# A change to a kernel

A Trainium2 kernel in Tile for eight cores. Each change is traced through the code before it is run; then its result is given, and at the end why.

## The inputs

From the reference program:

~~~python
kernel_name = 'mk_seq_postln_d1_jaxref_r4_9e5422'
~~~

The reference program's inputs, by name, type and shape, before any split over the cores:

~~~text
L0_attn_x: bfloat16 [4, 1024, 512]
L0_attn_Wq_sem: bfloat16 [512, 512]
L0_attn_Wk_sem: bfloat16 [512, 128]
L0_attn_Wq_geo: bfloat16 [512, 512]
L0_attn_Wk_geo: bfloat16 [512, 128]
L0_attn_Wv: bfloat16 [512, 256]
L0_attn_Wo: bfloat16 [1024, 512]
L0_attn_logit_scale: bfloat16 [16]
L0_ffn_SU_ug: bfloat16 [512]
L0_ffn_SU_dp: bfloat16 [2048]
L0_ffn_Wscale_ug: bfloat16 [4096]
L0_ffn_Wscale_dp: bfloat16 [512]
L0_ffn_W_up: bfloat16 [2048, 512]
L0_ffn_W_gate: bfloat16 [2048, 512]
L0_ffn_W_down: bfloat16 [512, 2048]
~~~

## The kernel

This version passes the check below. Parts that the changes do not touch are left out, as marked.

~~~python
import numpy as np
import ml_dtypes
import concourse.bass as bass
import concourse.tile as tile
from concourse import mybir
from contextlib import ExitStack
F32 = mybir.dt.float32
BF = mybir.dt.bfloat16
ACT = mybir.ActivationFunctionType
ALU = mybir.AluOpType
AX = mybir.AxisListType
ALL8 = ("core_a", "core_b", "hbm")
NEG = -1.0e9
def input_shard_spec():
    return {
        "L0_attn_x": (("core_a", "core_b"), None, None),
        "L0_ffn_W_up": (ALL8, None),
        "L0_ffn_W_gate": (ALL8, None),
        "L0_ffn_W_down": (ALL8, None),
        "L0_ffn_Wscale_dp": (ALL8,),
    }
def _bf(a):
    return np.ascontiguousarray(np.asarray(a, np.float32).astype(ml_dtypes.bfloat16))
C_ID, C_H, C_HN, C_DS, C_M4, C_M8, C_M2, C_VM, C_END = 0, 128, 256, 384, 400, 404, 412, 414, 478
T_C, T_K, T_QR, T_M, T_LM, T_END = 0, 432, 560, 1584, 1632, 2144
# ... lines 26 to 87 left out
def kernel(tc, ins, outs):
# ... lines 89 to 91 left out
    V, S, G, PE, SY = nc.vector, nc.scalar, nc.gpsimd, nc.tensor, nc.sync
    pid = SY.partition_id()
    half = SY.snap(pid % 2)
    x_in = ins["L0_attn_x"]
    with ExitStack() as es:
        cst = es.enter_context(tc.sbuf_pool(name="cst", bufs=1))
        wk2 = es.enter_context(tc.sbuf_pool(name="wk2", bufs=2))
        ovp = es.enter_context(tc.sbuf_pool(name="ovp", bufs=1))
        psf = es.enter_context(tc.psum_pool(name="psf", bufs=5))
        psl = es.enter_context(tc.psum_pool(name="psl", bufs=3))
        def ps():
            return psf.tile([128, 512], F32, name="f")
        def pl_():
            return psl.tile([128, 512], F32, name="l")
        def pt():
            return ps()[:].bitcast(BF)
        def ptl():
            return pl_()[:].bitcast(BF)
        K = 1024
        OFF = dict(
            oall=0, wqs=0, qg=8 * K, ra=12 * K, rb=14 * K, wqG=16 * K, wT=20 * K, wkv=24 * K, z=28 * K,
            hB=32 * K, om=36 * K, bf0=32 * K, bf1=36 * K,
            hA=40 * K, wds=40 * K, wus=44 * K, wgs=46 * K, selS=48 * K, selG=49 * K, selA=50 * K,
        )
        def sb(shape, dt, name):
            if name in OFF:
                return ovp.tile(shape, dt, name=name, offset=OFF[name])
            return cst.tile(shape, dt, name=name)
        const = sb([128, C_END], BF, "const")
        wus = sb([128, 2, 512], BF, "wus")
        wgs = sb([128, 2, 512], BF, "wgs")
        vec = sb([128, 16], BF, "vec")
        xa = sb([128, 8, 512], BF, "xa")
        xv = x_in[0]
        wkv = sb([128, 4, 512], BF, "wkv")
        tab = sb([128, T_END], BF, "tab")
        wqs = sb([128, 4, 2, 512], BF, "wqs")
        lsb = sb([128, 16], BF, "lsb")
        wds = sb([64, 16, 128], BF, "wds")
        abtab = sb([128, 6], F32, "abtab")
        wo = sb([128, 8, 512], BF, "wo")
        wsc = ins["L0_ffn_Wscale_ug"]
        def ldx(dst, start, n):
            SY.dma_start(out=dst, in_=xv[bass.ds(start, n * 128), :].rearrange("(j p) d -> p j d", p=128))
        def ldt(a, b):
            SY.dma_start(out=tab[:, a:b], in_=tabs["tab"][bass.ds(half, 1), :, a:b].rearrange("a p n -> p (a n)"))
        S.dma_start(out=const[:], in_=tabs["const"][:, :])
        for nm, a, b in (("L0_attn_Wk_geo", 0, 128), ("L0_attn_Wk_sem", 128, 256), ("L0_attn_Wv", 256, 512)):
            S.dma_start(out=wkv[:, :, a:b], in_=ins[nm][:, :].rearrange("(p c) n -> p c n", c=4))
        S.dma_start(out=wus[:], in_=ins["L0_ffn_W_up"][:, :].rearrange("(t p) n -> p t n", p=128))
        S.dma_start(out=wgs[:], in_=ins["L0_ffn_W_gate"][:, :].rearrange("(t p) n -> p t n", p=128))
        G.dma_start(out=vec[:, 6:10], in_=ins["L0_ffn_SU_ug"][:].rearrange("(t p) -> p t", p=128))
        G.dma_start(out=lsb[:], in_=ins["L0_attn_logit_scale"][:].partition_broadcast(128))
        G.dma_start(out=vec[0:64, 10:11], in_=ins["L0_ffn_Wscale_dp"][:].rearrange("(t p) -> p t", p=64))
        ldx(xa[:, 3:4, :], half * 128 + 768, 1)
        ldx(xa[:, 7:8, :], half * (-128) + 896, 1)
        ldx(xa[:, 0:3, :], half * 384, 3)
        for u in range(2):
            SY.dma_start(
                out=vec[:, 2 * u : 2 * u + 2], in_=wsc[bass.ds(pid * 256 + 2048 * u, 256)].rearrange("(t p) -> p t", p=128)
            )
        SY.dma_start(out=vec[:, 4:6], in_=ins["L0_ffn_SU_dp"][bass.ds(pid * 256, 256)].rearrange("(t p) -> p t", p=128))
        ldt(0, T_QR)
        ldx(xa[:, 4:7, :], half * (-384) + 384, 3)
        for i, nm in ((1, "L0_attn_Wq_geo"), (0, "L0_attn_Wq_sem")):
            SY.dma_start(out=wqs[:, :, i, :], in_=ins[nm][:, :].rearrange("(p c) n -> p c n", c=4))
        ldt(T_QR, T_END)
        SY.dma_start(out=wo[:], in_=ins["L0_attn_Wo"][:, :].rearrange("(c p) n -> p c n", p=128))
        SY.dma_start(out=abtab[:], in_=tabs["abtab"][bass.ds(half, 1), :, :].rearrange("a p n -> p (a n)"))
        SY.dma_start(out=wds[:].rearrange("p a n -> p (a n)"), in_=ins["L0_ffn_W_down"][:, :])
        warm = sb([128, 1], F32, "warm")
        V.memset(warm[:], 0.0)
        S.activation(out=warm[:], in_=warm[:], func=ACT.Exp)
        wz = sb([128, 512], BF, "wz")
        V.memset(wz[:], 0.0)
        p = ps()
        for _ in range(11):
            PE.matmul(p[:], wz[:, 0:128], wz[:], start=True, stop=True)
        ident, hp, hn = (const[:, a : a + 128] for a in (C_ID, C_H, C_HN))
        hm4, hm8, hm2 = const[:, C_M4 : C_M4 + 4], const[:, C_M8 : C_M8 + 8], const[:, C_M2 : C_M2 + 2]
        wug = [sb([128, 8, 1024], BF, f"wug{s}") for s in range(2)]
        wd = sb([128, 8, 1024], BF, "wd")
        ces = ExitStack()
        cc = ces.enter_context(
            tc.collective(replica_groups=[list(range(8))], shared_outs=[wug[0][:], wug[1][:], wd[:]], sems=3)
        )
        xT = sb([128, 4, 5, 128], BF, "xT")
        def xpose(slot, tl, eng):
            p = ptl() if slot > 2 else pt()
            for c in range(4):
                PE.transpose(p[:, 128 * c : 128 * c + 128], xa[:, tl, c::4], ident)
            src = p[:, 0:512].rearrange("p (c t) -> p c t", c=4)
            if eng is V:
                V.tensor_copy(xT[:, :, slot, :], src)
            else:
                S.copy(xT[:, :, slot, :], src)
        xpose(3, 3, V)
        xpose(4, 7, S)
        xpose(0, 0, V)
        xpose(1, 1, S)
        xpose(2, 2, V)
        kT = sb([128, 4, 2, 256], BF, "kT")
        G.memset(kT[:], 0.0)
        knA = sb([128, 8, 2, 64], BF, "knA")
        vn = sb([128, 2, 256], BF, "vn")
        pk, pv_ = pl_(), pl_()
        for i, slot in enumerate((3, 4)):
            for c in range(4):
                PE.matmul(pk[:, 256 * i : 256 * i + 256], xT[:, c, slot, :], wkv[:, c, 0:256], start=(c == 0), stop=(c == 3))
            for c in range(4):
                PE.matmul(pv_[:, 256 * i : 256 * i + 256], xT[:, c, slot, :], wkv[:, c, 256:512], start=(c == 0), stop=(c == 3))
        pk4 = pk[:].rearrange("p (i k g d) -> p i k g d", i=2, k=2, g=4)
        t1 = sb([128, 2, 4, 32], F32, "t1")
        t2 = sb([128, 2, 4, 32], F32, "t2")
# ... lines 206 to 227 left out
        for i in range(2):
            for g in range(4):
                PE.transpose(
                    p[:, g * 256 + i * 128 : g * 256 + i * 128 + 128],
                    knA[:, 4 * i + g].rearrange("p a b -> p (a b)"),
                    ident,
                )
        for s in range(2):
            r = slice(64 * s, 64 * s + 64)
            (V.tensor_copy if s else S.copy)(kT[r, :, s, :], p[r, :].rearrange("p (g n) -> p g n", g=4))
        wsu = sb([128, 2], F32, "wsu")
        V.tensor_tensor(out=wsu[:], in0=vec[:, 0:2], in1=vec[:, 4:6], op=ALU.mult)
        sug = sb([128, 4], F32, "sug")
        V.tensor_scalar(out=sug[:], in0=vec[:, 6:10], scalar1=float(512.0**-0.5), scalar2=None, op0=ALU.mult)
        diag = sb([128, 4, 128], BF, "diag")
        for t in range(2):
            V.tensor_scalar(out=diag[:, t], in0=ident, scalar1=wsu[:, t : t + 1], scalar2=None, op0=ALU.mult)
            V.tensor_scalar(out=diag[:, 2 + t], in0=ident, scalar1=vec[:, 2 + t : 3 + t], scalar2=None, op0=ALU.mult)
        wT = sb([128, 4, 2, 2, 128], BF, "wT")
        for c in range(4):
            p = ps()
            for s in range(2):
                for u in range(2):
                    r = 2 * s + u
                    PE.matmul(
                        p[:, 128 * r : 128 * r + 128], (wgs if u else wus)[:, s, 128 * c : 128 * c + 128], diag[:, 2 * u + s], start=True, stop=True
                    )
            dst = wT[:, c].rearrange("p s u n -> p (s u n)")
            if c % 2:
                S.copy(dst, p[:])
            else:
                V.tensor_copy(dst, p[:])
        def had_mm(s):
            r = []
            for co2 in range(2):
                p = ps()
                r.append(p)
                for k in range(2):
                    co = 2 * co2 + k
                    for ci in range(4):
                        hm = hn if bin(ci & co).count("1") % 2 else hp
                        PE.matmul(
                            p[:, 256 * k : 256 * k + 256],
                            hm,
                            wT[:, ci, s].rearrange("p u n -> p (u n)"),
                            start=(ci == 0),
                            stop=(ci == 3),
                        )
            return r
        def had_evac(s, ps_, eng):
            wugm = sb([128, 4, 256], BF, f"wugm{s}")
            for co in range(4):
                src = ps_[co // 2][:, 256 * (co % 2) : 256 * (co % 2) + 256]
                if eng[co] is S:
                    S.activation(out=wugm[:, co, :], in_=src, func=ACT.Copy, scale=sug[:, co : co + 1])
                else:
                    V.tensor_scalar(out=wugm[:, co, :], in0=src, scalar1=sug[:, co : co + 1], scalar2=None, op0=ALU.mult)
            cc.remote_dma_broadcast_einops(
                wug[s][:], wugm[:].rearrange("p c n -> p (c n)"), remote_sem=cc.sems[s], repeat="R p f -> S p R f"
            )
        had_evac(0, had_mm(0), (V, S, V, S))
        selS = sb([128, 4, 4, 32], BF, "selS")
        idg = ident.rearrange("p (g d) -> p g d", g=4)
        G.tensor_copy(selS[:], idg.unsqueeze(2).to_broadcast([128, 4, 4, 32]))
        selG = sb([128, 2, 2, 2, 4, 16], BF, "selG")
        for ch in range(2):
            for s in range(2):
                src = idg[:, 2 * ch : 2 * ch + 2, 16 * s : 16 * s + 16]
                G.tensor_copy(selG[:, ch, s], src.unsqueeze(2).to_broadcast([128, 2, 4, 16]))
        selA = sb([128, 4, 64], BF, "selA")
        G.memset(selA[:], 0.0)
        G.tensor_copy(selA[:, :, 0:32], idg)
        selB = sb([128, 2, 8, 64], BF, "selB")
        G.memset(selB[:], 0.0)
        for s in range(2):
            G.tensor_copy(selB[:, s, :, 32 + 16 * s : 48 + 16 * s], ident.rearrange("p (h d) -> p h d", h=8))
        lsc = sb([128, 16], F32, "lsc")
        S.activation(out=lsc[:], in_=lsb[:], func=ACT.Exp)
        V.tensor_scalar(out=lsc[:], in0=lsc[:], scalar1=float(1.0 / np.sqrt(32.0)), scalar2=None, op0=ALU.mult)
        def head_scale(mask, n, name):
            tmp = sb([128, 16 // n, n], F32, name + "t")
            V.tensor_tensor(
                out=tmp[:],
                in0=lsc[:].rearrange("p (a n) -> p a n", n=n),
                in1=mask.unsqueeze(1).to_broadcast([128, 16 // n, n]),
                op=ALU.mult,
            )
            r = sb([128, 16 // n], F32, name)
            V.tensor_reduce(out=r[:], in_=tmp[:], axis=AX.X, op=ALU.add)
            return r
        sc4, sc8 = head_scale(hm4, 4, "sc4"), head_scale(hm8, 8, "sc8")
        z = sb([128, 4, 432], BF, "z")
        for c in range(4):
# ... lines 321 to 325 left out
            PE.matmul(p[:, 396:432], xa[:, 7, c::4], tab[:, 396:432], start=False, stop=True)
            S.copy(z[:, c], p[:, 0:432])
        zb = z[:, :, 0:396].rearrange("p c (n k) -> p c n k", k=33)
        def zmean(c, n):
            return z[:, c, 32 : 32 + 33 * (n - 1) + 1 : 33]
        wkx = sb([128, 4, 4, 2, 16], BF, "wkx")
        wkg = wkv[:, :, 0:128].rearrange("p c (g s d) -> p c g s d", g=4, s=2)
        G.tensor_scalar(out=wkx[:, :, :, 0], in0=wkg[:, :, :, 1], scalar1=-1.0, scalar2=None, op0=ALU.mult)
        G.tensor_copy(wkx[:, :, :, 1], wkg[:, :, :, 0])
        pg = ps()
        pgv = pg[:, 0:192].rearrange("p (n f) -> p n f", f=16)
        for c in range(4):
            PE.matmul(pgv, wkv[:, c, 0:128], zb[:, c, :, 0:16], start=(c == 0), stop=False)
        for c in range(4):
            PE.matmul(pgv, wkx[:, c].rearrange("p g s d -> p (g s d)"), zb[:, c, :, 16:32], start=False, stop=(c == 3))
        pm = ps()
        for c in range(4):
            PE.matmul(pm[:, 0:12], wkv[:, c, 128:256], zmean(c, 12), start=(c == 0), stop=(c == 3))
        for g in range(4):
            for c in range(4):
                for s in range(2):
                    PE.matmul(
                        pm[64 * s : 64 * s + 64, 16 + 16 * g : 16 + 16 * g + 13],
                        wkv[:, c, 256 + 64 * g : 320 + 64 * g],
                        zmean(c, 13),
                        start=False,
                        stop=(c == 3),
                        skip_group_check=True,
                    )
        gsel = sb([128, 12, 16], F32, "gsel")
        V.tensor_tensor(out=gsel[:], in0=pgv, in1=const[:, C_DS : C_DS + 16].unsqueeze(1).to_broadcast([128, 12, 16]), op=ALU.mult)
# ... lines 357 to 364 left out
        for ch in range(2):
# ... lines 366 to 380 left out
        for jj in range(2):
# ... lines 382 to 386 left out
            )
        wqG = sb([128, 4, 2, 2, 8, 16], BF, "wqG")
        for ch in range(2):
            for s in range(2):
                V.tensor_copy(
                    wqG[:, :, ch, s],
                    wqs[:, :, 1, 256 * ch : 256 * ch + 256].rearrange("p c (h s d) -> p s c h d", h=8, s=2)[:, s],
                )
        xo = xT[:, :, 0:4, :].rearrange("p c t n -> p c (t n)")
        qg = sb([128, 2, 2, 512], BF, "qg")
        qr = sb([128, 2, 2, 512], BF, "qr")
        ra = sb([128, 2, 512], BF, "ra")
        rb = sb([128, 2, 512], BF, "rb")
        cosb, sinb = tab[:, T_QR : T_QR + 512], tab[:, T_QR + 512 : T_QR + 1024]
        for ch in range(2):
# ... lines 402 to 406 left out
            G.tensor_tensor(out=qr[:, 0, ch], in0=qg[:, 0, ch], in1=cosb, op=ALU.mult)
            V.tensor_tensor(out=qr[:, 1, ch], in0=qg[:, 0, ch], in1=sinb, op=ALU.mult)
            V.tensor_tensor(out=rb[:, ch], in0=qg[:, 1, ch], in1=cosb, op=ALU.mult)
            V.tensor_tensor(out=ra[:, ch], in0=qg[:, 1, ch], in1=sinb, op=ALU.mult)
            V.tensor_tensor(out=qr[:, 1, ch], in0=qr[:, 1, ch], in1=rb[:, ch], op=ALU.add)
            V.tensor_tensor(out=qr[:, 0, ch], in0=qr[:, 0, ch], in1=ra[:, ch], op=ALU.subtract)
        qS = sb([128, 4, 512], BF, "qS")
        for g in range(4):
            p = ps()
            for c in range(4):
                PE.matmul(p[:], wqs[:, c, 0, 128 * g : 128 * g + 128], xo[:, c], start=(c == 0), stop=(c == 3))
            S.activation(out=qS[:, g, :], in_=p[:], func=ACT.Copy, scale=sc4[:, g : g + 1])
        vwo = sb([104, 2, 512], BF, "vwo")
        qL = sb([128, 8, 128], BF, "qL")
        for b in range(2):
            p = pl_()
# ... lines 423 to 431 left out
        def mexp(t):
            return tab[:, T_M + 12 * t : T_M + 12 * t + 12].unsqueeze(1).to_broadcast([128, 16, 12])
# ... lines 434 to 437 left out
        def ln_stats(zz, sfx=""):
            st = wk2.tile([128, 6], F32, name="st" + sfx)
            V.bn_stats(st[:], zz)
            mv = wk2.tile([128, 2], F32, name="mv" + sfx)
            V.bn_aggr(mv[:], st[:])
            rs = wk2.tile([128, 1], F32, name="rs" + sfx)
            V.tensor_scalar(out=rs[:], in0=mv[:, 1:2], scalar1=1e-5, scalar2=None, op0=ALU.add)
            G.tensor_tensor(out=rs[:], in0=rs[:], in1=mhalf[:], op=ALU.pow)
            return mv, rs
        def ln_apply(dst, zz, mv, rs):
            V.tensor_scalar(out=dst, in0=zz, scalar1=mv[:, 0:1], scalar2=rs[:, 0:1], op0=ALU.subtract, op1=ALU.mult)
        def ln_apply_act(dst, zz, mv, rs):
            nb = wk2.tile([128, 1], F32, name="nb")
            V.scalar_tensor_tensor(out=nb[:], in0=mv[:, 0:1], scalar=-1.0, in1=rs[:], op0=ALU.mult, op1=ALU.mult)
            S.activation(out=dst, in_=zz, func=ACT.Identity, scale=rs[:, 0:1], bias=nb[:, 0:1])
        def x2_transpose(t, q, eng):
            for c in range(4):
                PE.transpose(q[:, 128 * c : 128 * c + 128], x2[:, t, 128 * c : 128 * c + 128], ident)
            src = q[:, 0:512].rearrange("p (c n) -> p c n", c=4)
            (eng.copy if eng is S else eng.tensor_copy)(x2T[:, :, 128 * t : 128 * t + 128], src)
# ... lines 458 to 479 left out
        nm = sb([128, 16], F32, "nm")
# ... lines 481 to 483 left out
        lp = {}
        def pair_mm(hg):
            p = lp[hg] = pl_()
            PE.matmul(p[:], qL[:, hg], kT[:, hg // 2].rearrange("p s n -> p (s n)"), start=True, stop=False)
            PE.matmul(p[:], ident, lmask, start=False, stop=True)
        def pair_max(hg):
            ml = wk2.tile([128, 2], F32, name="ml")
            V.tensor_reduce(out=ml[:], in_=lp[hg][:].rearrange("p (h n) -> p h n", h=2), axis=AX.X, op=ALU.max, negate=True)
            r = slice(2 * hg, 2 * hg + 2)
            V.tensor_tensor(out=nm[:, r], in0=nm[:, r], in1=ml[:], op=ALU.min)
        def pair_exp(hg):
            for s in range(2):
                h = 2 * hg + s
                S.activation(
                    out=pl[:, h, :], in_=lp[hg][:, 256 * s : 256 * s + 256], func=ACT.Exp, bias=nm[:, h : h + 1], accum_out=lsum[:, h : h + 1]
                )
        sdp = sb([64, 1], F32, "sdp")
        V.tensor_scalar(out=sdp[:], in0=vec[0:64, 10:11], scalar1=float(2048.0**-0.5), scalar2=None, op0=ALU.mult)
        ddp = sb([64, 64], BF, "ddp")
        V.tensor_scalar(out=ddp[:], in0=const[0:64, C_ID : C_ID + 64], scalar1=sdp[:, 0:1], scalar2=None, op0=ALU.mult)
# ... lines 504 to 506 left out
        hA = sb([128, 16, 384], BF, "hA")
        hB = sb([128, 16, 128], BF, "hB")
        order = [2 * r + s for s in range(2) for r in range(8)]
        def wsl(m, u, c):
            o = 256 * c + 128 * u
            return wug[m % 2][:, m // 2, o : o + 128]
        up = {}
        def up_mm(m):
            pgt, pu = up[m] = ps(), ps()
            for dstp, u in ((pgt, 1), (pu, 0)):
                for c in range(4):
                    PE.matmul(dstp[:, 0:384], wsl(m, u, c), x2T[:, c, 0:384], start=(c == 0), stop=(c == 3))
        def up_act(m):
            pgt, pu = up[m]
            sg = wk2.tile([128, 384], BF, name="sg")
            S.activation(out=sg[:], in_=pgt[:, 0:384], func=ACT.Silu)
            V.tensor_tensor(out=hA[:, m, :], in0=pu[:, 0:384], in1=sg[:], op=ALU.mult)
        ET = mybir.EngineType
        es.enter_context(tc.manual_schedule(engines={ET.PE, ET.DVE, ET.Activation, ET.Pool}))
        pA, pB, pL = ps(), ps(), pl_()
        pool_scores(pA[:, 0:192], 0)
        pool_scores(pA[:, 192:384], 1)
# ... lines 529 to 538 left out
        V.tensor_reduce(out=nm[:], in_=vL, axis=AX.X, op=ALU.max, negate=True)
        S.copy(smL[:], vL)
        vwo = sb([104, 2, 512], BF, "vwo")
        for a in range(2):
            p = ps()
            for j in range(4):
                PE.matmul(p[0:104, :], vbd[:, 4 * a + j].rearrange("p h n -> p (h n)"), wo[:, 4 * a + j, :], start=(j == 0), stop=(j == 3))
            S.copy(vwo[:, a, :], p[0:104, :])
        had_evac(1, had_mm(1), (S, S, S, S))
        V.tensor_reduce(out=suR[:], in_=smR[:], axis=AX.X, op=ALU.add)
        V.reciprocal(suR[:], suR[:])
        V.tensor_tensor(out=ppR[:, :, 0:12], in0=smR[:], in1=suR[:].unsqueeze(2).to_broadcast([128, 48, 12]), op=ALU.mult)
        V.tensor_scalar(
            out=ppR[:, 0:16, 0:12], in0=ppR[:, 0:16, 0:12], scalar1=abtab[:, 0:1], scalar2=abtab[:, 4:5], op0=ALU.mult, op1=ALU.add
        )
        q = pt()
        for k in range(6):
            PE.transpose(q[0:104, 128 * k : 128 * k + 128], ppR[:, 8 * k : 8 * k + 8].rearrange("p h n -> p (h n)"), ident)
        pair_max(0)
        pair_exp(0)
        V.tensor_copy(pTR[:].rearrange("p a n -> p (a n)"), q[0:104, 0:768])
        pair_mm(2)
        pair_max(1)
        pair_exp(1)
        pos = []
        for t in range(3):
            p = ps()
            pos.append(p)
            PE.matmul(p[:], ident, xa[:, t, :], start=True, stop=False)
            for a in range(2):
                PE.matmul(p[:], pTR[:, 2 * t + a, :], vwo[:, a, :], start=False, stop=(a == 1))
        ms = [ln_stats(pos[0][:], "0"), ln_stats(pos[1][:], "1")]
        ln_apply_act(x2[:, 0, :], pos[0][:], *ms[0])
        ms.append(ln_stats(pos[2][:], "2"))
        ln_apply_act(x2[:, 1, :], pos[1][:], *ms[1])
        pair_mm(3)
        x2_transpose(0, pt(), V)
        ln_apply_act(x2[:, 2, :], pos[2][:], *ms[2])
        pair_max(2)
        pair_exp(2)
        x2_transpose(1, pt(), V)
        pair_mm(4)
        pair_max(3)
        pair_exp(3)
        x2_transpose(2, pt(), V)
        pair_mm(5)
        pair_max(4)
        pair_exp(4)
        cc.wait_inc(cc.sems[0], 16, acquire=[wug[0][:]])
        up_mm(order[0])
        pair_mm(6)
        pair_max(5)
        pair_exp(5)
        pair_mm(7)
        up_mm(order[1])
        pair_max(6)
        pair_exp(6)
        pair_max(7)
        pair_exp(7)
        exL = sb([128, 16, 12], F32, "exL")
        G.tensor_tensor(out=smL[:], in0=smL[:], in1=nm[:].unsqueeze(2).to_broadcast([128, 16, 12]), op=ALU.add)
        S.activation(out=exL[:], in_=smL[:], func=ACT.Exp)
        up_act(order[0])
        su = sb([128, 16], F32, "su")
        V.tensor_reduce(out=su[:], in_=exL[:], axis=AX.X, op=ALU.add)
        V.tensor_tensor(out=su[:], in0=su[:], in1=lsum[:], op=ALU.add)
        ri = sb([128, 16], F32, "ri")
        V.reciprocal(ri[:], su[:])
        G.tensor_tensor(out=ppL[:, :, 0:12], in0=exL[:], in1=ri[:].unsqueeze(2).to_broadcast([128, 16, 12]), op=ALU.mult)
        up_act(order[1])
        aT = sb([128, 8, 128], BF, "aT")
        wdT = sb([128, 16, 64], BF, "wdT")
        bf0 = sb([128, 16, 64], F32, "bf0")
        bf1 = sb([128, 16, 64], F32, "bf1")
        wdm = sb([128, 16, 64], BF, "wdm")
        def wd_transpose():
            for a in range(2):
                p = pl_()
                for m in range(8):
                    PE.matmul(p[:, 64 * m : 64 * m + 64], wds[:, 8 * a + m, :], ddp[:], start=True, stop=True)
                S.copy(wdT[:, 8 * a : 8 * a + 8, :].rearrange("p a n -> p (a n)"), p[:])
        def wd_hadamard():
            for a in range(2):
                p = pl_()
# ... lines 623 to 634 left out
            )
        def norm(g):
            for h in range(4 * g, 4 * g + 4):
                V.tensor_scalar(out=pl[:, h, :], in0=pl[:, h, :], scalar1=ri[:, h : h + 1], scalar2=None, op0=ALU.mult)
        plTs = {}
        def ptrans(g):
            q = ptl()
            qv = q[:].rearrange("p (h i n) -> p h i n", h=4, i=2)
            for h in range(4):
                for i in range(2):
                    PE.transpose(qv[:, h, i], pl[:, 4 * g + h, 128 * i : 128 * i + 128], ident)
            plTs[g] = plT = wk2.tile([128, 4, 2, 128], BF, name="plT")
            (S.copy if g % 2 else V.tensor_copy)(plT[:].rearrange("p h i n -> p (h i n)"), q[:])
        def pvmul(g):
            pa = pl_()
            for s in range(2):
                for i in range(2):
                    PE.matmul(
                        pa[64 * s : 64 * s + 64, 0:256],
                        vn[:, i, 64 * g : 64 * g + 64],
                        plTs[g][:].rearrange("p (a s) i n -> p s i a n", s=2)[:, s, i],
                        start=(i == 0),
                        stop=(i == 1),
                    )
            (V.tensor_copy if g % 2 else S.copy)(aT[:, 2 * g : 2 * g + 2, :].rearrange("p a n -> p (a n)"), pa[:, 0:256])
        pTL = sb([104, 2, 128], BF, "pTL")
        loc = {}
        def ppl_trans():
            q = ptl()
            for a in range(2):
                PE.transpose(q[0:104, 128 * a : 128 * a + 128], ppL[:, 8 * a : 8 * a + 8].rearrange("p h n -> p (h n)"), ident)
            V.tensor_copy(pTL[:].rearrange("p a n -> p (a n)"), q[0:104, 0:256])
        def out_proj():
            p = loc["p"] = pl_()
            PE.matmul(p[:], ident, xa[:, 3, :], start=True, stop=False)
            for a in range(2):
                PE.matmul(p[:], pTL[:, a, :], vwo[:, a, :], start=False, stop=False)
            for j in range(8):
                PE.matmul(p[:], aT[:, j, :], wo[:, j, :], start=False, stop=(j == 7))
        def local_ln():
            mv, rs = ln_stats(loc["p"][:], "3")
            ln_apply(x2[:, 3, :], loc["p"][:], mv, rs)
        steps = {
            2: (wd_transpose, lambda: norm(0)),
            3: (wd_hadamard, lambda: norm(1)),
            4: (lambda: ptrans(0), lambda: norm(2)),
            5: (lambda: pvmul(0), lambda: ptrans(1), lambda: norm(3)),
            6: (lambda: pvmul(1), lambda: ptrans(2)),
            7: (lambda: pvmul(2), lambda: ptrans(3)),
            8: (lambda: pvmul(3), ppl_trans),
            10: (out_proj, local_ln),
            13: (lambda: x2_transpose(3, ptl(), V),),
        }
        for k in range(2, 16):
            if k == 8:
                cc.wait_inc(cc.sems[1], 16, acquire=[wug[1][:]])
            for f in steps.get(k, ()):
                f()
            up_mm(order[k])
            up_act(order[k])
        cc.wait_inc(cc.sems[2], 16, acquire=[wd[:]])
        ces.close()
        om = sb([128, 4, 512], BF, "om")
        oall = sb([128, 4, 8, 512], BF, "oall")
        c2 = es.enter_context(
            tc.collective(replica_groups=[list(range(8))], shared_outs=[oall[:, t] for t in range(4)], sems=4)
        )
        def up_b():
            for b in range(4):
                pgt, pu = ps(), ps()
                ms = order[4 * b : 4 * b + 4]
                for dstp, u in ((pgt, 1), (pu, 0)):
                    for k, m in enumerate(ms):
                        for c in range(4):
                            PE.matmul(dstp[:, 128 * k : 128 * k + 128], wsl(m, u, c), x2T[:, c, 384:512], start=(c == 0), stop=(c == 3))
                sg = wk2.tile([128, 512], BF, name="sgB")
                S.activation(out=sg[:], in_=pgt[:], func=ACT.Silu)
                V.tensor_tensor(
                    out=hB[:, ms[0] : ms[0] + 7 : 2, :],
                    in0=pu[:].rearrange("p (k n) -> p k n", k=4),
                    in1=sg[:].rearrange("p (k n) -> p k n", k=4),
                    op=ALU.mult,
                )
        def down(t):
            p = pl_()
            if t == 3:
                PE.matmul(p[:], ident, x2[:, t, :], start=True, stop=False)
            for k, m in enumerate(order):
                lh = hA[:, m, 128 * t : 128 * t + 128] if t < 3 else hB[:, m, :]
                PE.matmul(
                    p[:].rearrange("p (r o) -> p r o", r=8),
                    lh,
                    wd[:, :, 64 * m : 64 * m + 64],
                    start=(k == 0 and t < 3),
                    stop=(k == 15),
                )
            if t < 3:
                zz = wk2.tile([128, 512], F32, name="zz")
                V.tensor_tensor(out=zz[:], in0=p[:], in1=x2[:, t, :], op=ALU.add)
                src = zz
            else:
                src = p
            mv, rs = ln_stats(src[:], "o")
            ln_apply(om[:, t, :], src[:], mv, rs)
            c2.remote_dma_broadcast_einops(oall[:, t], om[:, t, :], remote_sem=c2.sems[t], repeat="R p f -> S p R f")
            c2.wait_inc(c2.sems[t], 16, acquire=[oall[:, t]])
            ov = out[:, :, :]
            for h in range(2):
                base = 384 * h + 128 * t if t < 3 else 768 + 128 * h
                src = oall[:, t].rearrange("p (b h) d -> p h b d", h=2)[:, h]
                SY.dma_start(out=ov[:, base : base + 128, :].rearrange("b p d -> p b d"), in_=src)
        down(0)
        down(1)
        up_b()
        down(2)
        down(3)
~~~

## The check

Each version is built for the chip and then run in the instruction-level simulator with its race detector on. The run must end, and the outputs must be finite and agree with the reference within bounds. A version can fail by a data race, a semaphore race, a deadlock, NaN or inf, wrong values, a read of memory that it has not written, or a refusal by the build. The simulator fills memory that was never written with NaN and refuses most reads of bytes that still belong to an earlier tile. Tile gives a tile its slot at its first write; tiles of one tag take their slots in the order in which the code first writes them, while other ready work may be reordered; a deadlock over slots is found when the kernel is built.

## Change 1, to the kernel above

~~~diff
--- before.py
+++ after.py
@@ -109,9 +109,9 @@
             return pl_()[:].bitcast(BF)
         K = 1024
         OFF = dict(
-            oall=0, wqs=0, qg=8 * K, ra=12 * K, rb=14 * K, wqG=16 * K, wT=20 * K, wkv=24 * K, z=28 * K,
+            oall=0, wqs=0, qg=8 * K, ra=12 * K, rb=14 * K, wqG=16 * K, wT=20 * K, wkg=24 * K, wks=25 * K, wv=26 * K, z=28 * K,
             hB=32 * K, om=36 * K, bf0=32 * K, bf1=36 * K,
-            hA=40 * K, wds=40 * K, wus=44 * K, wgs=46 * K, selS=48 * K, selG=49 * K, selA=50 * K,
+            hA=40 * K, wus=44 * K, wgs=46 * K, selS=48 * K, selG=49 * K, selA=50 * K,
         )
         def sb(shape, dt, name):
             if name in OFF:
@@ -123,9 +123,11 @@
         vec = sb([128, 16], BF, "vec")
         xa = sb([128, 8, 512], BF, "xa")
         xv = x_in[0]
-        wkv = sb([128, 4, 512], BF, "wkv")
+        wkg = sb([128, 4, 128], BF, "wkg")
+        wks = sb([128, 4, 128], BF, "wks")
+        wv = sb([128, 4, 256], BF, "wv")
         tab = sb([128, T_END], BF, "tab")
-        wqs = sb([128, 4, 2, 512], BF, "wqs")
+        wqs = sb([128, 2, 4, 512], BF, "wqs")
         lsb = sb([128, 16], BF, "lsb")
         wds = sb([64, 16, 128], BF, "wds")
         abtab = sb([128, 6], F32, "abtab")
@@ -135,35 +137,43 @@
             SY.dma_start(out=dst, in_=xv[bass.ds(start, n * 128), :].rearrange("(j p) d -> p j d", p=128))
         def ldt(a, b):
             SY.dma_start(out=tab[:, a:b], in_=tabs["tab"][bass.ds(half, 1), :, a:b].rearrange("a p n -> p (a n)"))
+        gpid = G.partition_id()
+        ldx(xa[:, 3:4, :], half * 128 + 768, 1)
         S.dma_start(out=const[:], in_=tabs["const"][:, :])
-        for nm, a, b in (("L0_attn_Wk_geo", 0, 128), ("L0_attn_Wk_sem", 128, 256), ("L0_attn_Wv", 256, 512)):
-            S.dma_start(out=wkv[:, :, a:b], in_=ins[nm][:, :].rearrange("(p c) n -> p c n", c=4))
-        S.dma_start(out=wus[:], in_=ins["L0_ffn_W_up"][:, :].rearrange("(t p) n -> p t n", p=128))
-        S.dma_start(out=wgs[:], in_=ins["L0_ffn_W_gate"][:, :].rearrange("(t p) n -> p t n", p=128))
-        G.dma_start(out=vec[:, 6:10], in_=ins["L0_ffn_SU_ug"][:].rearrange("(t p) -> p t", p=128))
-        G.dma_start(out=lsb[:], in_=ins["L0_attn_logit_scale"][:].partition_broadcast(128))
-        G.dma_start(out=vec[0:64, 10:11], in_=ins["L0_ffn_Wscale_dp"][:].rearrange("(t p) -> p t", p=64))
-        ldx(xa[:, 3:4, :], half * 128 + 768, 1)
+        for nm, dst in (("L0_attn_Wk_geo", wkg), ("L0_attn_Wk_sem", wks), ("L0_attn_Wv", wv)):
+            S.dma_start(out=dst[:], in_=ins[nm][:, :].rearrange("(p c) n -> p c n", c=4))
         ldx(xa[:, 7:8, :], half * (-128) + 896, 1)
         ldx(xa[:, 0:3, :], half * 384, 3)
-        for u in range(2):
-            SY.dma_start(
-                out=vec[:, 2 * u : 2 * u + 2], in_=wsc[bass.ds(pid * 256 + 2048 * u, 256)].rearrange("(t p) -> p t", p=128)
-            )
-        SY.dma_start(out=vec[:, 4:6], in_=ins["L0_ffn_SU_dp"][bass.ds(pid * 256, 256)].rearrange("(t p) -> p t", p=128))
         ldt(0, T_QR)
         ldx(xa[:, 4:7, :], half * (-384) + 384, 3)
-        for i, nm in ((1, "L0_attn_Wq_geo"), (0, "L0_attn_Wq_sem")):
-            SY.dma_start(out=wqs[:, :, i, :], in_=ins[nm][:, :].rearrange("(p c) n -> p c n", c=4))
-        ldt(T_QR, T_END)
+        G.dma_start(out=lsb[:], in_=ins["L0_attn_logit_scale"][:].partition_broadcast(128))
+        for u in range(2):
+            G.dma_start(
+                out=vec[:, 2 * u : 2 * u + 2], in_=wsc[bass.ds(gpid * 256 + 2048 * u, 256)].rearrange("(t p) -> p t", p=128)
+            )
+        G.dma_start(out=vec[:, 4:6], in_=ins["L0_ffn_SU_dp"][bass.ds(gpid * 256, 256)].rearrange("(t p) -> p t", p=128))
+        G.dma_start(out=vec[:, 6:10], in_=ins["L0_ffn_SU_ug"][:].rearrange("(t p) -> p t", p=128))
+        SY.dma_start(out=wqs[:, 1], in_=ins["L0_attn_Wq_geo"][:, :].rearrange("(p c) n -> p c n", c=4))
+        ldt(T_QR, T_LM)
+        SY.dma_start(out=wus[:], in_=ins["L0_ffn_W_up"][:, :].rearrange("(t p) n -> p t n", p=128))
+        SY.dma_start(out=wgs[:], in_=ins["L0_ffn_W_gate"][:, :].rearrange("(t p) n -> p t n", p=128))
+        SY.dma_start(out=wqs[:, 0], in_=ins["L0_attn_Wq_sem"][:, :].rearrange("(p c) n -> p c n", c=4))
+        ldt(T_LM, T_END)
         SY.dma_start(out=wo[:], in_=ins["L0_attn_Wo"][:, :].rearrange("(c p) n -> p c n", p=128))
+        SY.dma_start(out=wds[:].rearrange("p a n -> p (a n)"), in_=ins["L0_ffn_W_down"][:, :])
+        G.dma_start(out=vec[0:64, 10:11], in_=ins["L0_ffn_Wscale_dp"][:].rearrange("(t p) -> p t", p=64))
         SY.dma_start(out=abtab[:], in_=tabs["abtab"][bass.ds(half, 1), :, :].rearrange("a p n -> p (a n)"))
-        SY.dma_start(out=wds[:].rearrange("p a n -> p (a n)"), in_=ins["L0_ffn_W_down"][:, :])
         warm = sb([128, 1], F32, "warm")
         V.memset(warm[:], 0.0)
         S.activation(out=warm[:], in_=warm[:], func=ACT.Exp)
         wz = sb([128, 512], BF, "wz")
         V.memset(wz[:], 0.0)
+        kT = sb([128, 4, 2, 256], BF, "kT")
+        selA = sb([128, 4, 64], BF, "selA")
+        selB = sb([128, 2, 8, 64], BF, "selB")
+        V.memset(selA[:], 0.0)
+        V.memset(selB[:], 0.0)
+        V.memset(kT[:], 0.0)
         p = ps()
         for _ in range(11):
             PE.matmul(p[:], wz[:, 0:128], wz[:], start=True, stop=True)
@@ -175,6 +185,17 @@
         cc = ces.enter_context(
             tc.collective(replica_groups=[list(range(8))], shared_outs=[wug[0][:], wug[1][:], wd[:]], sems=3)
         )
+        selS = sb([128, 4, 4, 32], BF, "selS")
+        idg = ident.rearrange("p (g d) -> p g d", g=4)
+        G.tensor_copy(selS[:], idg.unsqueeze(2).to_broadcast([128, 4, 4, 32]))
+        selG = sb([128, 2, 2, 2, 4, 16], BF, "selG")
+        for ch in range(2):
+            for s in range(2):
+                src = idg[:, 2 * ch : 2 * ch + 2, 16 * s : 16 * s + 16]
+                G.tensor_copy(selG[:, ch, s], src.unsqueeze(2).to_broadcast([128, 2, 4, 16]))
+        G.tensor_copy(selA[:, :, 0:32], idg)
+        for s in range(2):
+            G.tensor_copy(selB[:, s, :, 32 + 16 * s : 48 + 16 * s], ident.rearrange("p (h d) -> p h d", h=8))
         xT = sb([128, 4, 5, 128], BF, "xT")
         def xpose(slot, tl, eng):
             p = ptl() if slot > 2 else pt()
@@ -190,16 +211,16 @@
         xpose(0, 0, V)
         xpose(1, 1, S)
         xpose(2, 2, V)
-        kT = sb([128, 4, 2, 256], BF, "kT")
-        G.memset(kT[:], 0.0)
         knA = sb([128, 8, 2, 64], BF, "knA")
         vn = sb([128, 2, 256], BF, "vn")
         pk, pv_ = pl_(), pl_()
         for i, slot in enumerate((3, 4)):
             for c in range(4):
-                PE.matmul(pk[:, 256 * i : 256 * i + 256], xT[:, c, slot, :], wkv[:, c, 0:256], start=(c == 0), stop=(c == 3))
+                PE.matmul(pk[:, 256 * i : 256 * i + 128], xT[:, c, slot, :], wkg[:, c], start=(c == 0), stop=(c == 3))
             for c in range(4):
-                PE.matmul(pv_[:, 256 * i : 256 * i + 256], xT[:, c, slot, :], wkv[:, c, 256:512], start=(c == 0), stop=(c == 3))
+                PE.matmul(pk[:, 256 * i + 128 : 256 * i + 256], xT[:, c, slot, :], wks[:, c], start=(c == 0), stop=(c == 3))
+            for c in range(4):
+                PE.matmul(pv_[:, 256 * i : 256 * i + 256], xT[:, c, slot, :], wv[:, c], start=(c == 0), stop=(c == 3))
         pk4 = pk[:].rearrange("p (i k g d) -> p i k g d", i=2, k=2, g=4)
         t1 = sb([128, 2, 4, 32], F32, "t1")
         t2 = sb([128, 2, 4, 32], F32, "t2")
@@ -235,72 +256,6 @@
         for s in range(2):
             r = slice(64 * s, 64 * s + 64)
             (V.tensor_copy if s else S.copy)(kT[r, :, s, :], p[r, :].rearrange("p (g n) -> p g n", g=4))
-        wsu = sb([128, 2], F32, "wsu")
-        V.tensor_tensor(out=wsu[:], in0=vec[:, 0:2], in1=vec[:, 4:6], op=ALU.mult)
-        sug = sb([128, 4], F32, "sug")
-        V.tensor_scalar(out=sug[:], in0=vec[:, 6:10], scalar1=float(512.0**-0.5), scalar2=None, op0=ALU.mult)
-        diag = sb([128, 4, 128], BF, "diag")
-        for t in range(2):
-            V.tensor_scalar(out=diag[:, t], in0=ident, scalar1=wsu[:, t : t + 1], scalar2=None, op0=ALU.mult)
-            V.tensor_scalar(out=diag[:, 2 + t], in0=ident, scalar1=vec[:, 2 + t : 3 + t], scalar2=None, op0=ALU.mult)
-        wT = sb([128, 4, 2, 2, 128], BF, "wT")
-        for c in range(4):
-            p = ps()
-            for s in range(2):
-                for u in range(2):
-                    r = 2 * s + u
-                    PE.matmul(
-                        p[:, 128 * r : 128 * r + 128], (wgs if u else wus)[:, s, 128 * c : 128 * c + 128], diag[:, 2 * u + s], start=True, stop=True
-                    )
-            dst = wT[:, c].rearrange("p s u n -> p (s u n)")
-            if c % 2:
-                S.copy(dst, p[:])
-            else:
-                V.tensor_copy(dst, p[:])
-        def had_mm(s):
-            r = []
-            for co2 in range(2):
-                p = ps()
-                r.append(p)
-                for k in range(2):
-                    co = 2 * co2 + k
-                    for ci in range(4):
-                        hm = hn if bin(ci & co).count("1") % 2 else hp
-                        PE.matmul(
-                            p[:, 256 * k : 256 * k + 256],
-                            hm,
-                            wT[:, ci, s].rearrange("p u n -> p (u n)"),
-                            start=(ci == 0),
-                            stop=(ci == 3),
-                        )
-            return r
-        def had_evac(s, ps_, eng):
-            wugm = sb([128, 4, 256], BF, f"wugm{s}")
-            for co in range(4):
-                src = ps_[co // 2][:, 256 * (co % 2) : 256 * (co % 2) + 256]
-                if eng[co] is S:
-                    S.activation(out=wugm[:, co, :], in_=src, func=ACT.Copy, scale=sug[:, co : co + 1])
-                else:
-                    V.tensor_scalar(out=wugm[:, co, :], in0=src, scalar1=sug[:, co : co + 1], scalar2=None, op0=ALU.mult)
-            cc.remote_dma_broadcast_einops(
-                wug[s][:], wugm[:].rearrange("p c n -> p (c n)"), remote_sem=cc.sems[s], repeat="R p f -> S p R f"
-            )
-        had_evac(0, had_mm(0), (V, S, V, S))
-        selS = sb([128, 4, 4, 32], BF, "selS")
-        idg = ident.rearrange("p (g d) -> p g d", g=4)
-        G.tensor_copy(selS[:], idg.unsqueeze(2).to_broadcast([128, 4, 4, 32]))
-        selG = sb([128, 2, 2, 2, 4, 16], BF, "selG")
-        for ch in range(2):
-            for s in range(2):
-                src = idg[:, 2 * ch : 2 * ch + 2, 16 * s : 16 * s + 16]
-                G.tensor_copy(selG[:, ch, s], src.unsqueeze(2).to_broadcast([128, 2, 4, 16]))
-        selA = sb([128, 4, 64], BF, "selA")
-        G.memset(selA[:], 0.0)
-        G.tensor_copy(selA[:, :, 0:32], idg)
-        selB = sb([128, 2, 8, 64], BF, "selB")
-        G.memset(selB[:], 0.0)
-        for s in range(2):
-            G.tensor_copy(selB[:, s, :, 32 + 16 * s : 48 + 16 * s], ident.rearrange("p (h d) -> p h d", h=8))
         lsc = sb([128, 16], F32, "lsc")
         S.activation(out=lsc[:], in_=lsb[:], func=ACT.Exp)
         V.tensor_scalar(out=lsc[:], in0=lsc[:], scalar1=float(1.0 / np.sqrt(32.0)), scalar2=None, op0=ALU.mult)
@@ -329,24 +284,24 @@
         def zmean(c, n):
             return z[:, c, 32 : 32 + 33 * (n - 1) + 1 : 33]
         wkx = sb([128, 4, 4, 2, 16], BF, "wkx")
-        wkg = wkv[:, :, 0:128].rearrange("p c (g s d) -> p c g s d", g=4, s=2)
-        G.tensor_scalar(out=wkx[:, :, :, 0], in0=wkg[:, :, :, 1], scalar1=-1.0, scalar2=None, op0=ALU.mult)
-        G.tensor_copy(wkx[:, :, :, 1], wkg[:, :, :, 0])
+        wkg5 = wkg[:].rearrange("p c (g s d) -> p c g s d", g=4, s=2)
+        G.tensor_scalar(out=wkx[:, :, :, 0], in0=wkg5[:, :, :, 1], scalar1=-1.0, scalar2=None, op0=ALU.mult)
+        G.tensor_copy(wkx[:, :, :, 1], wkg5[:, :, :, 0])
         pg = ps()
         pgv = pg[:, 0:192].rearrange("p (n f) -> p n f", f=16)
         for c in range(4):
-            PE.matmul(pgv, wkv[:, c, 0:128], zb[:, c, :, 0:16], start=(c == 0), stop=False)
+            PE.matmul(pgv, wkg[:, c], zb[:, c, :, 0:16], start=(c == 0), stop=False)
         for c in range(4):
             PE.matmul(pgv, wkx[:, c].rearrange("p g s d -> p (g s d)"), zb[:, c, :, 16:32], start=False, stop=(c == 3))
         pm = ps()
         for c in range(4):
-            PE.matmul(pm[:, 0:12], wkv[:, c, 128:256], zmean(c, 12), start=(c == 0), stop=(c == 3))
+            PE.matmul(pm[:, 0:12], wks[:, c], zmean(c, 12), start=(c == 0), stop=(c == 3))
         for g in range(4):
             for c in range(4):
                 for s in range(2):
                     PE.matmul(
                         pm[64 * s : 64 * s + 64, 16 + 16 * g : 16 + 16 * g + 13],
-                        wkv[:, c, 256 + 64 * g : 320 + 64 * g],
+                        wv[:, c, 64 * g : 64 * g + 64],
                         zmean(c, 13),
                         start=False,
                         stop=(c == 3),
@@ -390,7 +345,7 @@
             for s in range(2):
                 V.tensor_copy(
                     wqG[:, :, ch, s],
-                    wqs[:, :, 1, 256 * ch : 256 * ch + 256].rearrange("p c (h s d) -> p s c h d", h=8, s=2)[:, s],
+                    wqs[:, 1, :, 256 * ch : 256 * ch + 256].rearrange("p c (h s d) -> p s c h d", h=8, s=2)[:, s],
                 )
         xo = xT[:, :, 0:4, :].rearrange("p c t n -> p c (t n)")
         qg = sb([128, 2, 2, 512], BF, "qg")
@@ -410,13 +365,64 @@
             V.tensor_tensor(out=ra[:, ch], in0=qg[:, 1, ch], in1=sinb, op=ALU.mult)
             V.tensor_tensor(out=qr[:, 1, ch], in0=qr[:, 1, ch], in1=rb[:, ch], op=ALU.add)
             V.tensor_tensor(out=qr[:, 0, ch], in0=qr[:, 0, ch], in1=ra[:, ch], op=ALU.subtract)
+        wsu = sb([128, 2], F32, "wsu")
+        V.tensor_tensor(out=wsu[:], in0=vec[:, 0:2], in1=vec[:, 4:6], op=ALU.mult)
+        sug = sb([128, 4], F32, "sug")
+        V.tensor_scalar(out=sug[:], in0=vec[:, 6:10], scalar1=float(512.0**-0.5), scalar2=None, op0=ALU.mult)
+        diag = sb([128, 4, 128], BF, "diag")
+        for t in range(2):
+            V.tensor_scalar(out=diag[:, t], in0=ident, scalar1=wsu[:, t : t + 1], scalar2=None, op0=ALU.mult)
+            V.tensor_scalar(out=diag[:, 2 + t], in0=ident, scalar1=vec[:, 2 + t : 3 + t], scalar2=None, op0=ALU.mult)
+        wT = sb([128, 4, 2, 2, 128], BF, "wT")
+        for c in range(4):
+            p = ps()
+            for s in range(2):
+                for u in range(2):
+                    r = 2 * s + u
+                    PE.matmul(
+                        p[:, 128 * r : 128 * r + 128], (wgs if u else wus)[:, s, 128 * c : 128 * c + 128], diag[:, 2 * u + s], start=True, stop=True
+                    )
+            dst = wT[:, c].rearrange("p s u n -> p (s u n)")
+            if c % 2:
+                S.copy(dst, p[:])
+            else:
+                V.tensor_copy(dst, p[:])
+        def had_mm(s, co2):
+            p = ps()
+            for k in range(2):
+                co = 2 * co2 + k
+                for ci in range(4):
+                    hm = hn if bin(ci & co).count("1") % 2 else hp
+                    PE.matmul(
+                        p[:, 256 * k : 256 * k + 256],
+                        hm,
+                        wT[:, ci, s].rearrange("p u n -> p (u n)"),
+                        start=(ci == 0),
+                        stop=(ci == 3),
+                    )
+            return p
+        wugm = [sb([128, 4, 256], BF, f"wugm{s}") for s in range(2)]
+        def had_evac(s, co2, p, eng):
+            for k in range(2):
+                co = 2 * co2 + k
+                src = p[:, 256 * k : 256 * k + 256]
+                if eng[k] is S:
+                    S.activation(out=wugm[s][:, co, :], in_=src, func=ACT.Copy, scale=sug[:, co : co + 1])
+                else:
+                    V.tensor_scalar(out=wugm[s][:, co, :], in0=src, scalar1=sug[:, co : co + 1], scalar2=None, op0=ALU.mult)
+        def had_send(s):
+            cc.remote_dma_broadcast_einops(
+                wug[s][:], wugm[s][:].rearrange("p c n -> p (c n)"), remote_sem=cc.sems[s], repeat="R p f -> S p R f"
+            )
+        for co2 in range(2):
+            had_evac(0, co2, had_mm(0, co2), (V, S))
+        had_send(0)
         qS = sb([128, 4, 512], BF, "qS")
         for g in range(4):
             p = ps()
             for c in range(4):
-                PE.matmul(p[:], wqs[:, c, 0, 128 * g : 128 * g + 128], xo[:, c], start=(c == 0), stop=(c == 3))
+                PE.matmul(p[:], wqs[:, 0, c, 128 * g : 128 * g + 128], xo[:, c], start=(c == 0), stop=(c == 3))
             S.activation(out=qS[:, g, :], in_=p[:], func=ACT.Copy, scale=sc4[:, g : g + 1])
-        vwo = sb([104, 2, 512], BF, "vwo")
         qL = sb([128, 8, 128], BF, "qL")
         for b in range(2):
             p = pl_()
@@ -521,6 +527,12 @@
             sg = wk2.tile([128, 384], BF, name="sg")
             S.activation(out=sg[:], in_=pgt[:, 0:384], func=ACT.Silu)
             V.tensor_tensor(out=hA[:, m, :], in0=pu[:, 0:384], in1=sg[:], op=ALU.mult)
+        def up_tanh(m):
+            pgt, pu = up[m]
+            sg = wk2.tile([128, 384], BF, name="sg")
+            S.activation(out=sg[:], in_=pgt[:, 0:384], func=ACT.Tanh, scale=0.5)
+            V.scalar_tensor_tensor(out=sg[:], in0=sg[:], scalar=1.0, in1=pgt[:, 0:384], op0=ALU.add, op1=ALU.mult)
+            V.scalar_tensor_tensor(out=hA[:, m, :], in0=pu[:, 0:384], scalar=0.5, in1=sg[:], op0=ALU.mult, op1=ALU.mult)
         ET = mybir.EngineType
         es.enter_context(tc.manual_schedule(engines={ET.PE, ET.DVE, ET.Activation, ET.Pool}))
         pA, pB, pL = ps(), ps(), pl_()
@@ -544,7 +556,7 @@
             for j in range(4):
                 PE.matmul(p[0:104, :], vbd[:, 4 * a + j].rearrange("p h n -> p (h n)"), wo[:, 4 * a + j, :], start=(j == 0), stop=(j == 3))
             S.copy(vwo[:, a, :], p[0:104, :])
-        had_evac(1, had_mm(1), (S, S, S, S))
+        pw = [had_mm(1, 0)]
         V.tensor_reduce(out=suR[:], in_=smR[:], axis=AX.X, op=ALU.add)
         V.reciprocal(suR[:], suR[:])
         V.tensor_tensor(out=ppR[:, :, 0:12], in0=smR[:], in1=suR[:].unsqueeze(2).to_broadcast([128, 48, 12]), op=ALU.mult)
@@ -557,9 +569,8 @@
         pair_max(0)
         pair_exp(0)
         V.tensor_copy(pTR[:].rearrange("p a n -> p (a n)"), q[0:104, 0:768])
-        pair_mm(2)
+        had_evac(1, 0, pw[0], (S, S))
         pair_max(1)
-        pair_exp(1)
         pos = []
         for t in range(3):
             p = ps()
@@ -567,6 +578,9 @@
             PE.matmul(p[:], ident, xa[:, t, :], start=True, stop=False)
             for a in range(2):
                 PE.matmul(p[:], pTR[:, 2 * t + a, :], vwo[:, a, :], start=False, stop=(a == 1))
+        pair_exp(1)
+        pw.append(had_mm(1, 1))
+        pair_mm(2)
         ms = [ln_stats(pos[0][:], "0"), ln_stats(pos[1][:], "1")]
         ln_apply_act(x2[:, 0, :], pos[0][:], *ms[0])
         ms.append(ln_stats(pos[2][:], "2"))
@@ -575,6 +589,8 @@
         x2_transpose(0, pt(), V)
         ln_apply_act(x2[:, 2, :], pos[2][:], *ms[2])
         pair_max(2)
+        had_evac(1, 1, pw[1], (S, S))
+        had_send(1)
         pair_exp(2)
         x2_transpose(1, pt(), V)
         pair_mm(4)
@@ -589,23 +605,23 @@
         pair_mm(6)
         pair_max(5)
         pair_exp(5)
-        pair_mm(7)
-        up_mm(order[1])
+        up_tanh(order[0])
         pair_max(6)
         pair_exp(6)
+        up_mm(order[1])
+        pair_mm(7)
+        up_tanh(order[1])
         pair_max(7)
         pair_exp(7)
         exL = sb([128, 16, 12], F32, "exL")
         G.tensor_tensor(out=smL[:], in0=smL[:], in1=nm[:].unsqueeze(2).to_broadcast([128, 16, 12]), op=ALU.add)
         S.activation(out=exL[:], in_=smL[:], func=ACT.Exp)
-        up_act(order[0])
         su = sb([128, 16], F32, "su")
         V.tensor_reduce(out=su[:], in_=exL[:], axis=AX.X, op=ALU.add)
         V.tensor_tensor(out=su[:], in0=su[:], in1=lsum[:], op=ALU.add)
         ri = sb([128, 16], F32, "ri")
         V.reciprocal(ri[:], su[:])
         G.tensor_tensor(out=ppL[:, :, 0:12], in0=exL[:], in1=ri[:].unsqueeze(2).to_broadcast([128, 16, 12]), op=ALU.mult)
-        up_act(order[1])
         aT = sb([128, 8, 128], BF, "aT")
         wdT = sb([128, 16, 64], BF, "wdT")
         bf0 = sb([128, 16, 64], F32, "bf0")
@@ -675,14 +691,14 @@
             mv, rs = ln_stats(loc["p"][:], "3")
             ln_apply(x2[:, 3, :], loc["p"][:], mv, rs)
         steps = {
-            2: (wd_transpose, lambda: norm(0)),
-            3: (wd_hadamard, lambda: norm(1)),
-            4: (lambda: ptrans(0), lambda: norm(2)),
-            5: (lambda: pvmul(0), lambda: ptrans(1), lambda: norm(3)),
-            6: (lambda: pvmul(1), lambda: ptrans(2)),
-            7: (lambda: pvmul(2), lambda: ptrans(3)),
-            8: (lambda: pvmul(3), ppl_trans),
-            10: (out_proj, local_ln),
+            3: (wd_transpose, lambda: norm(0), lambda: norm(1)),
+            4: (wd_hadamard,),
+            5: (lambda: ptrans(0), lambda: norm(2)),
+            6: (lambda: pvmul(0), lambda: ptrans(1), lambda: norm(3)),
+            7: (lambda: pvmul(1), lambda: ptrans(2)),
+            8: (lambda: pvmul(2), lambda: ptrans(3)),
+            9: (lambda: pvmul(3), ppl_trans),
+            11: (out_proj, local_ln),
             13: (lambda: x2_transpose(3, ptl(), V),),
         }
         for k in range(2, 16):
@@ -691,7 +707,7 @@
             for f in steps.get(k, ()):
                 f()
             up_mm(order[k])
-            up_act(order[k])
+            (up_tanh if k == 2 else up_act)(order[k])
         cc.wait_inc(cc.sems[2], 16, acquire=[wd[:]])
         ces.close()
         om = sb([128, 4, 512], BF, "om")
@@ -745,6 +761,6 @@
                 SY.dma_start(out=ov[:, base : base + 128, :].rearrange("b p d -> p b d"), in_=src)
         down(0)
         down(1)
+        down(2)
         up_b()
-        down(2)
         down(3)
~~~

### Trace

1. The diff, in order.
 - `OFF`: `wkv` (24K) becomes `wkg` 24K, `wks` 25K, `wv` 26K; `wds` leaves `ovp` for `cst`.
 - Tiles: `wqs` becomes [128,2,4,512].
 - Loads: reordered; `vec` loads go to the Pool queue with `gpid`; `tab` is split at T_LM.
 - Memsets of `kT`, `selA`, `selB` go to Vector, early; the `selS`/`selG` copies move up.
 - `pk` is built from `wkg` and `wks`, `pv_` from `wv`; `pg`, `pm`, `wkx`, `wqG`, `qS` are re-indexed.
 - The `wsu`/`diag`/`wT`/`had` block moves after the rotated queries; `had_mm`/`had_evac` work per `co2`, with a separate `had_send`; an early `vwo` goes.
 - `up_tanh` is added for three `m`.
 - Manual section: had(1), `pair_mm`, `up_mm` are reordered (tags f and l).
 - `steps` shift by about one; `up_b` follows `down(2)`.

2. Overlay bytes. `wkg` is 4·128·2 = 1024 (24K–25K), `wks` 25K–26K, `wv` 2048 (26K–28K), `z` 3456 from 28K. `wT` 4096 fills 20K–24K and `wqs` 8192 fills 0–8K. No tile meets a live neighbour. `hA` is 16·384·2 = 12288, 40K–52K, covering `wus`, `wgs`, `selS`, `selG`, `selA`. The printed reads of `wus`/`wgs` end with `wT`, ahead of the manual section.

3. Does the earlier `hA` write wait on something behind it? It is now `up_tanh(order[0])`, ahead of `pair_max(6)`. With `wds` at 40K, that Vector write would wait for `wd_transpose` on PE at k=3, behind `pair_mm(7)` and `up_mm(order[2])`; the latter needs a slot that `up_tanh(order[0])` frees. That would be a cycle, but `wds` is absent from the new `OFF`, so `sb` gives it its own bytes in `cst`.

4. Does `cst` have 4096 bytes more? Printed tiles: const 956, xa 8192, tab 4288, wds 4096, wo 8192, wz 1024, wug and wd 49152, xT 5120, kT 4096, knA 2048, vn 1024, t1 and t2 2048, diag 1024, wugm 4096, selB 2048, wkx 1024, gsel 768, qr and qS 8192, vwo 2048, qL 2048, exL 768, aT/wdT/wdm 6144, pTL 512: 118908. wk2 holds 2·(768+2048+1024+2048) = 11776 plus small ones; `ovp` 53248. Together 183932. `pl`, `x2`, `x2T`, `ppR`, `smR`, `pTR`, `vbd` and others are created in omitted lines; by their use they add roughly 24 KB (`pl` 8192, `x2` and `x2T` 4096 each). That makes about 208 KB against about 212,800. The total cannot be formed exactly; an open risk.

5. New loads. `gpid * 256 + 2048 * u` at core 7, u=1 is 1792+2048 = 3840, plus 256 = 4096: the same range as with `pid`. The register belongs to the Pool queue that issues the DMA. Columns 0:2, 2:4, 4:6, 6:10 and 10:11 are all written before their reads in `wsu`, `sug`, `diag`, `sdp`. `tab`: 0–560, 560–1632, 1632–2144 leave no gap. `wus`, `wgs`, `wds` still have one load each.

6. Memsets. `selA` is zeroed by Vector, then columns 0:32 are copied by Pool: Tile orders that cross-engine overlap. `kT` is zeroed before the per-half copies, and `ident` is defined before `idg`.

7. `pk` bank. For i=0: four geo matmuls into 0:128, then four sem into 128:256; i=1 uses 256:384 and 384:512. Each start clears the bank's written-bits but not its data, as the Trainium skill's PSUM page states; each prior group has finished, so its sums stay. Column order (geo, sem) matches the `k` axis of `pk4`.

8. Re-indexing. `wqs[:, 1, :, 256*ch:...]` is [128,4,256] with p c (h s d), as before; `wqs[:, 0, c, ...]` matches the Wq_sem load. `wv[:, c, 64g:64g+64]` equals the old 256+64g columns. Lines 402 to 406 are left out; whether they index `wqs` is not shown.

9. Hadamard split. `co = 2*co2 + k`; `had_evac(0, ...)` with (V, S) gives V,S,V,S as before. All four `co` blocks of `wugm[0]` are written before `had_send(0)`. For s=1: blocks 0 and 1 after `pair_exp(0)`, blocks 2 and 3 ahead of `had_send(1)`. The wait for `sems[1]` is at k=8; every core sends before it.

10. Tag f, five slots, numbering from vwo0=1: vwo1 2, w0 3, q 4, pos0–2 5–7, w1 8, xt0–2 9–11, gt0 12, u0 13, gt1 14, u1 15, gt2 16, u2 17. w0 is freed by `had_evac(1, 0)` on Scalar, behind `pair_exp(0)` only; q by the `pTR` copy; pos0–2 by `ln_apply_act`; w1 by `had_evac(1, 1)`, whose matmuls precede `pair_mm(2)`; xt0–2 by their copies to `x2T`. At w1 at most w0 and pos0–2 are held, since pos0's matmuls read `vwo` and `pTR`; at gt0 and u0 xt0–2 are copied, since `up_mm` reads `x2T`. u2 needs gt0, freed by `up_tanh(order[0])`. Every wait points backwards.

11. Tag l, three slots. lp3 needs lp0's exp, lp5 needs lp2's, lp6 lp3's, lp7 lp4's. PE runs up_mm(0), pair_mm(6), up_mm(1), pair_mm(7); Vector runs pair_max(5), tanh(0), pair_max(6), tanh(1), pair_max(7). `pair_max(6)` needs only `pair_mm(6)`, and tanh(1) only up_mm(1). No loop.

12. Does `up_tanh` equal silu times up? sg = tanh(g/2); sg = (sg+1)·g; hA = 0.5·pu·sg = pu·g·sigmoid(g). Correct. Each `scalar_tensor_tensor` has one PSUM and one SBUF input, within the one-PSUM-input rule. The bf16 rounding of tanh costs up to about 2^-9·|g| in absolute terms, for 3 of 16 blocks and 384 columns; small before a sum and layernorm.

13. `steps`. norm 0 and 1 at k=3, ptrans(0) at 5, pvmul(0) then ptrans(1) at 6, ptrans(3) at 8 after norm(3) at 6, pvmul(3) and ppl_trans at 9, out_proj at 11, x2_transpose(3) at 13. Producers precede consumers, and `plT` never has more than two live. wd_transpose at 3 precedes wd_hadamard at 4; the latter's body is partly left out.

14. `up_b` after `down(2)`: `down(2)` reads `hA` only (t<3), `down(3)` reads `hB`, written by `up_b` before it. `bf0` under `hB` was last used around k=4. `up_b` uses tag f, `down` tag l, so neither starves the other.

15. Weighing. No order fault, slot cycle or wrong index appears. The riskiest new access is the `hA` write by `up_tanh(order[0])` over 40K–52K; it is closed by the `OFF` line without `wds`. What remains is the 4096 bytes in `cst` (a build refusal) and unseen lines. The forecast is a pass.

Verdict before the run: it passes the check (chance of passing: 76 in 100).

### Result

The version passed the check.

## Why change 1 passed

A near version deadlocked:

~~~text
concourse.bass_interp.DeadlockException: Deadlock detected!
Tile hA_574 (needed by I-798, InstTensorScalarPtr from kernel.py::536) is waiting for a slot of tag 'offset=40960 bytes=12288 bufs=1 align_bytes=32' of pool 'ovp' (bufs=1); live tiles on the bytes of that tag's free slots: wds_122.
Tile l_865 (needed by I-866, InstMatmult from kernel.py::635) is waiting for a slot of tag 'l' (without tag= or offset=, a tile's tag is its name) of pool 'psl' (bufs=3); all of that tag's slots are held by l_787, l_814, l_855.
If the tiles on a line above must be live at the same time, raise bufs= for their tag or give some of them another tag.
[cut]
~~~

From that version to this one:

~~~diff
--- before.py
+++ after.py
@@ -112,5 +112,5 @@
             oall=0, wqs=0, qg=8 * K, ra=12 * K, rb=14 * K, wqG=16 * K, wT=20 * K, wkg=24 * K, wks=25 * K, wv=26 * K, z=28 * K,
             hB=32 * K, om=36 * K, bf0=32 * K, bf1=36 * K,
-            hA=40 * K, wds=40 * K, wus=44 * K, wgs=46 * K, selS=48 * K, selG=49 * K, selA=50 * K,
+            hA=40 * K, wus=44 * K, wgs=46 * K, selS=48 * K, selG=49 * K, selA=50 * K,
         )
         def sb(shape, dt, name):
@@ -424,5 +424,4 @@
                 PE.matmul(p[:], wqs[:, 0, c, 128 * g : 128 * g + 128], xo[:, c], start=(c == 0), stop=(c == 3))
             S.activation(out=qS[:, g, :], in_=p[:], func=ACT.Copy, scale=sc4[:, g : g + 1])
-        vwo = sb([104, 2, 512], BF, "vwo")
         qL = sb([128, 8, 128], BF, "qL")
         for b in range(2):
~~~

The place that could most easily have broken is `up_tanh(order[0])`, now ahead of `pair_max(6)`. Its last instruction writes `hA`, which fills 40K–52K. The new `OFF` omits `wds`, so `sb` puts `wds` in `cst` and this write does not wait for it.

The near version kept `wds=40 * K`. Its message names `hA_574` waiting on live `wds_122`, and `l_865` waiting with all three `l` slots held.

The code gives the rest. `wds` is last read by `wd_transpose`, whose second `p = pl_()` is `l_865`: by the hunk headers line 635 of the near version is the matmul of `wd_transpose`, and `l_855` plus one tile, eight matmuls and one copy gives 865. Counted the same way, the holders are the tiles of `pair_mm(6)` (`l_787`) and `pair_mm(7)` (`l_814`) and the first `wd_transpose` tile (`l_855`). Vector sits at the `hA` write, so `pair_max(6)` and `pair_max(7)` never run. `pair_exp(6)` then holds Scalar, and the `S.copy` that would free the first tile is behind it.

The rule comes from the message and the check: a tile waits at its first write until earlier tiles on its bytes are released. That Vector and Scalar keep their written order here follows from `tc.manual_schedule`, whose `engines=` lists both.

The earlier kernel also had `wds` under `hA`. It was safe because `up_act(order[0])` came after `pair_exp(7)`, so both logit slots could free first. The dropped early `vwo` is not named in the message and is likely inert.

On a chip. No chip run of this version is shown, and a pass in the simulator leaves that open.

The trace in hindsight. The forecast was right. Step 3 decided it: it found `hA` over the old place of `wds` and the `OFF` line that removes the overlap.

Step 3 closes its cycle by the wrong link. It is true that "the latter needs a slot that `up_tanh(order[0])` frees", but that makes no cycle: the slot, `gt0`, is last read by the `scalar_tensor_tensor` before the `hA` write, so it frees even when that write is stuck. The message shows the cycle closing instead on tag `l`, at the first matmul of the second pass of `wd_transpose`.

Step 4's printed sums recount to 118908, 11776 and 183932. Its 24 KB rested on left-out tiles; the result settles that the build found space. Steps 8 and 13 left unseen lines open; the pass settles them for the check.

To carry over. When an instruction that first writes an overlaid tile moves earlier on an in-order engine, find the last reader of the older tile on those bytes, and check that the reader's own PSUM slots can be freed without anything queued behind the moved write.
